# A change to a kernel

A Trainium2 kernel in raw Bass. Each change is traced through the code before it is run; then its result is given, and at the end why.

## The inputs

From the reference program:

~~~python
kernel_name = 'mk_gnn_preln_d1_gnn_r8_3109e3'
_drawn_inputs = setup_inputs
def setup_inputs(seed: int=0):
    np.random.seed(seed)
    _w = jnp.asarray
    def _rec_inputs():
        import jax
        import jax.numpy as jnp
        _gk = jax.random.key(seed)
        x = -0.0003713 + 1 * jax.random.normal(jax.random.fold_in(_gk, 1), (6250, 256), jnp.float32)
        _s = jax.random.randint(jax.random.fold_in(_gk, 2), (100000,), 0, 6250, jnp.int32)
        _d = jax.random.randint(jax.random.fold_in(_gk, 3), (100000,), 0, 6250, jnp.int32)
        _loop = jnp.arange(6250, dtype=jnp.int32)
        src = jnp.concatenate([_s, _d, _loop])
        dst = jnp.concatenate([_d, _s, _loop])
        _o = jnp.argsort(dst, stable=True)
        src = src[_o]
        dst = dst[_o]
        edge_attr_65 = 0.000166551 + 1.00014 * jax.random.normal(jax.random.fold_in(_gk, 11), (206250, 65), jnp.float32)
        return (x, src, dst, edge_attr_65)
    x, src, dst, edge_attr_65 = _rec_inputs()
    def _L0_gnn_setup():
        import jax, jax.numpy as jnp
        import numpy as np
        N_NODES = 6250
        N_EDGES = 100000
        D = 256
        F_EDGE = 64
        LN_EPS = 1e-05
        key = jax.random.key(seed)
        ks = jax.random.split(key, 12)
        s = 0.05
        return {'x': jax.random.normal(ks[0], (N_NODES, D), jnp.float32), 'edge_index': jax.random.randint(ks[1], (2, N_EDGES), 0, N_NODES, jnp.int64), 'edge_attr': jax.random.normal(ks[2], (N_EDGES, F_EDGE + 1), jnp.float32), 'W_e1': jax.random.normal(ks[3], (D, F_EDGE), jnp.float32) * s, 'b_e1': jnp.zeros((D,), jnp.float32), 'W_e2': jax.random.normal(ks[4], (D, D), jnp.float32) * s, 'b_e2': jnp.zeros((D,), jnp.float32), 'W_le': jax.random.normal(ks[5], (D, D), jnp.float32) * s, 'b_le': jnp.zeros((D,), jnp.float32), 'W_g1': jax.random.normal(ks[6], (D, D), jnp.float32) * s, 'b_g1': jnp.zeros((D,), jnp.float32), 'ln_g': jnp.ones((D,), jnp.float32), 'ln_b': jnp.zeros((D,), jnp.float32), 'W_g2': jax.random.normal(ks[7], (D, D), jnp.float32) * s, 'b_g2': jnp.zeros((D,), jnp.float32)}
    _L0_gnn_all = _L0_gnn_setup()
    _L0_gnn_in = {k: v for k, v in _L0_gnn_all.items() if k in ('W_e1', 'b_e1', 'W_e2', 'b_e2', 'W_le', 'b_le', 'W_g1', 'b_g1', 'ln_g', 'ln_b', 'W_g2', 'b_g2')}
    del _L0_gnn_all
    return {'x': x, 'src': src, 'dst': dst, 'edge_attr_65': edge_attr_65, 'L0_gnn_W_e1': _L0_gnn_in['W_e1'], 'L0_gnn_b_e1': _L0_gnn_in['b_e1'], 'L0_gnn_W_e2': _L0_gnn_in['W_e2'], 'L0_gnn_b_e2': _L0_gnn_in['b_e2'], 'L0_gnn_W_le': _L0_gnn_in['W_le'], 'L0_gnn_b_le': _L0_gnn_in['b_le'], 'L0_gnn_W_g1': _L0_gnn_in['W_g1'], 'L0_gnn_b_g1': _L0_gnn_in['b_g1'], 'L0_gnn_ln_g': _L0_gnn_in['ln_g'], 'L0_gnn_ln_b': _L0_gnn_in['ln_b'], 'L0_gnn_W_g2': _L0_gnn_in['W_g2'], 'L0_gnn_b_g2': _L0_gnn_in['b_g2']}
def setup_inputs(seed=0):
    import zlib
    import numpy as np
    out = dict(_drawn_inputs(seed))
    spreads = {'L0_gnn_b_e1': (0.0, 2.0),
     'L0_gnn_b_e2': (0.0, 0.445),
     'L0_gnn_b_le': (0.0, 0.1),
     'L0_gnn_b_g1': (0.0, 2.0),
     'L0_gnn_ln_g': (1.0, 0.2),
     'L0_gnn_ln_b': (0.0, 0.1),
     'L0_gnn_b_g2': (0.0, 0.1)}
    factors = {'edge_attr_65': 4.079, 'L0_gnn_W_e1': 4.893}
    for name, (base, spread) in spreads.items():
        noise = np.random.default_rng([zlib.crc32(name.encode()), seed]).standard_normal(out[name].shape)
        drawn = base * np.exp(spread * noise) if base else spread * noise
        out[name] = jnp.asarray(drawn.astype(out[name].dtype))
    for name, factor in factors.items():
        out[name] = (out[name] * factor).astype(out[name].dtype)
    return out
~~~

## The kernel

This version passes the check below. Parts that the changes do not touch are left out, as marked.

~~~python
import concourse.bass as bass
from concourse import mybir
from contextlib import ExitStack
F32 = mybir.dt.float32
F32R = mybir.dt.float32r
I32 = mybir.dt.int32
ALU = mybir.AluOpType
ACT = mybir.ActivationFunctionType
AX = mybir.AxisListType
N = 6250
E = 206250
D = 256
F = 64
EPS = 1e-05
P = 128
NT = 49
NP = NT * P
LAST = N - (NT - 1) * P
ST = 125
NS = E // ST
TILES = (E + P - 1) // P
FULL = E // P
TAIL = E - FULL * P
UNITS = TILES // 4
GU = 7
# ... lines 26 to 36 stand in the diff
LATE = 8
FIRST = 8
ASIDE = 4
COUNT = 12
OWN = 9
HOLD = 2
NXT = 3
TILE_AFTER = {g: 6 * ((g - 3) // GU) + (g - 3) % GU for g in range(3, GROUPS) if (g - 3) % GU < GU - 1}
NEED = 8
NODE_GROUPS = [(4 * g, min(4, NT - 4 * g)) for g in range((NT + 3) // 4)]
def gnn(nc, x, src, dst, src_m, dst_m, pol_m, pol, first, attrT, attr_m, W_e1T, b_e1, b_e1r, W_e2, b_e2, W_leT, b_le,
        W_g1T, b_g1, ln_g, ln_b, W_g2T, b_g2, out):
    ctx = ExitStack()
    with ctx:
        tables = nc.dram_tensor("gather_table", [NP, D], F32, kind="Internal").ap()
        aggd = nc.dram_tensor("aggregate_table", [NP + P, D], F32, kind="Internal").ap()
        def sb(name, shape, dt=F32, c=ctx):
            return c.enter_context(nc.sbuf_tensor(name, shape, dt))
        def sem(name, c=ctx):
            return c.enter_context(nc.semaphore(name))
        bank = [ctx.enter_context(nc.psum_tensor(f"bank{i}", [P, 512], F32)) for i in range(8)]
        ident = sb("ident", [P, P])
        ones = sb("ones", [P, P])
# ... lines 60 to 66 stand in the diff
        onr = sb("onr", [P, P], F32R)
        eps = sb("eps", [P, 1])
        sidx = sb("sidx", [P, TILES], I32)
        slot = sb("slot", [P, TILES])
        gt = sb("gt", [P, TILES])
        base = sb("base", [P, GROUPS])
        base_i = sb("base_i", [1, GROUPS], I32)
        flag_i = sb("flag_i", [1, 1], I32)
        b1 = sb("b1", [P, 2])
        wc = sb("wc", [P, 2, D])
        c2 = sb("c2", [P, D])
        ble = sb("ble", [P, D])
        lng = sb("lng", [P, 2])
        lnb = sb("lnb", [P, 2])
        wg1 = sb("wg1", [P, 2, D])
        wg2 = sb("wg2", [P, 2, D])
        st = sb("st", [P, NT, 6])
        mv = sb("mv", [P, NT, 2])
        rs = sb("rs", [P, NT])
# ... lines 86 to 93 stand in the diff
            iota_i = sb("iota_i", [P, P], I32, c)
            dst_i = sb("dst_i", [P, TILES], I32, c)
            first_i = sb("first_i", [P, GROUPS], I32, c)
            need_i = sb("need_i", [P, NEED, GU], I32, c)
            need = sb("need", [P, GROUPS], F32, c)
            low2 = sb("low2", [P, 5], F32, c)
            bad = sb("bad", [P, 1], F32, c)
            s_w = sem("s_w", c)
            s_i = sem("s_i", c)
            s_m = sem("s_m", c)
            s_io = sem("s_io", c)
            s_z = sem("s_zp", c)
            s_c = sem("s_c", c)
            s_v = sem("s_v", c)
            s_bad = sem("s_bad", c)
# ... lines 109 to 115 stand in the diff
                (wle[:, :, :], W_leT.rearrange("(k p) n -> p k n", p=P)),
                (bg1[:, :], b_g1[None, :]),
                (lng[:, :], ln_g),
                (lnb[:, :], ln_b),
                (bg2[:, :], b_g2[None, :]),
            ]
            edges = [
                (dst_i[:, 0:FULL], dst_m), (dst_i[0:TAIL, FULL:TILES], dst[FULL * P:E][:, None]),
                (sidx[:, 0:FULL], src_m), (sidx[0:TAIL, FULL:TILES], src[FULL * P:E][:, None]),
                (gt[:, 0:FULL], pol_m), (gt[0:TAIL, FULL:TILES], pol[FULL * P:E][:, None]),
                (first_i[:, :], first[None, :].broadcast_to([P, GROUPS])),
            ]
            def weights(eng):
                for dst_ap, src_ap in loads:
                    eng.dma_start(dst_ap, src_ap).then_inc(s_w, 16)
            def indices(eng):
                eng.wait_ge(s_z, 3)
                for dst_ap, src_ap in edges:
                    eng.dma_start(dst_ap, src_ap).then_inc(s_i, 16)
            def gpsimd(eng):
                eng.memset(dst_i[:, FULL:TILES], 2 * NP).then_inc(s_z, 1)
                eng.memset(sidx[:, FULL:TILES], 0).then_inc(s_z, 1)
                eng.memset(gt[:, FULL:TILES], 0.0).then_inc(s_z, 1)
                eng.memset(ones[:, :], 1.0).then_inc(s_m, 1)
                eng.memset(onr[:, :].bitcast(F32), 1.0).then_inc(s_m, 1)
# ... lines 141 to 151 stand in the diff
                for k in range(2):
                    for m in range(2):
                        eng.matmul(bank[0][:, D * k:D * k + D], we2[:, m, P * k:P * k + P], wle[:, m, :],
                                   start=(m == 0), stop=(m == 1))
                for m in range(2):
                    last = eng.matmul(bank[1][:, 0:D], be2[:, m:m + 1].broadcast_to([P, P]), wle[:, m, :],
                                      start=(m == 0), stop=(m == 1))
# ... lines 159 to 165 stand in the diff
                n[0] += 1
                ins.then_inc(s_v, 1)
                eng.wait_ge(s_v, n[0])
            def vector(eng):
# ... lines 170 to 190 stand in the diff
                yield
            def slots_and_gates(eng):
                w = 4 * GU
                m = FULL // w
                sv = slot[:, 0:m * w].rearrange("p (g k) -> p g k", k=w)
                bv = base[:, 0:m].rearrange("p (g k) -> p g k", k=1).broadcast_to([P, m, w])
                eng.wait_ge(s_i, 16 * len(edges))
                eng.tensor_copy(base[:, :], first_i[:, :])
                link(eng, eng.tensor_copy(slot[:, :], dst_i[:, :]))
                link(eng, eng.tensor_scalar(base[:, :], base[:, :], float(TOP), None, ALU.min))
                yield
                eng.tensor_copy(base_i[:, :], base[0:1, :])
                eng.tensor_tensor(sv, bv, sv, ALU.subtract)
                eng.tensor_scalar(slot[:, m * w:TILES], slot[:, m * w:TILES], -1.0, base[:, m:m + 1],
                                  ALU.mult, ALU.add).then_inc(s_sl, 1)
                yield
                link(eng, eng.tensor_scalar(gt[:, :], gt[:, :], 0.0, 1.0, ALU.max, ALU.min))
                yield
                link(eng, eng.tensor_scalar(gt[:, :], gt[:, :], 0.01, None, ALU.add))
                yield
            def aside(eng):
                eng.memset(low2[:, :], 0.0)
                eng.tensor_copy(need[:, 3:GROUPS], need_i[:, :, :].rearrange("p a b -> p (a b)")[:, 0:GROUPS - 3])
                yield
                link(eng, eng.tensor_copy(g1r[0:1, :], bg1[:, :]))
                eng.tensor_tensor(g1r[32:33, :], bg1[:, :], g1r[0:1, :].bitcast(F32), ALU.subtract)
                yield
                link(eng, eng.tensor_copy(g2r[0:1, :], bg2[:, :]))
                eng.tensor_tensor(g2r[32:33, :], bg2[:, :], g2r[0:1, :].bitcast(F32), ALU.subtract).then_inc(s_gb, 1)
                yield
                eng.tensor_reduce(low2[:, 0:1], slot[:, 0:FULL], axis=AX.X, op=ALU.max)
                yield
                link(eng, eng.tensor_tensor(need[:, 3:GROUPS], base[:, 3:GROUPS], need[:, 3:GROUPS], ALU.subtract))
                eng.tensor_reduce(low2[:, 4:5], need[:, 3:GROUPS], axis=AX.X, op=ALU.min)
                yield
                eng.tensor_reduce(low2[:, 1:2], slot[:, 0:FULL], axis=AX.X, op=ALU.min)
                yield
                eng.tensor_copy(low2[0:TAIL, 2:3], slot[0:TAIL, FULL:TILES])
                link(eng, eng.tensor_copy(low2[0:TAIL, 3:4], slot[0:TAIL, FULL:TILES]))
                yield
                link(eng, eng.tensor_scalar(low2[:, 0:4:2], low2[:, 0:4:2], 0.0, None, ALU.is_gt))
                eng.tensor_scalar(low2[:, 4:5], low2[:, 4:5], 0.0, None, ALU.is_lt)
                link(eng, eng.tensor_scalar(low2[:, 1:4:2], low2[:, 1:4:2], float(1 - P), None, ALU.is_lt))
                eng.tensor_reduce(bad[:, 0:1], low2[:, :], axis=AX.X, op=ALU.max).then_inc(s_bad, 1)
                yield
# ... lines 236 to 238 left out
            return {"weights": weights, "indices": indices, "gpsimd": gpsimd, "fuse": fuse, "count_bad": count_bad,
                    "vector": vector, "edges": slots_and_gates, "aside": aside, "flag": flag, "s_i": s_i, "n_i": 16 * len(edges), "s_w": s_w,
                    "n_w": 16 * len(loads)}
        s_x = [sem(f"s_x{i}") for i in range(len(NODE_GROUPS))]
        def nodes(c, tag, s_o1, s_o, again, cx):
# ... lines 244 to 259 left out
            def loads(eng):
# ... lines 261 to 267 left out
            def stores(eng):
                for g, (t, n) in enumerate(NODE_GROUPS):
                    eng.wait_ge(s_hb, g + 1)
                    eng.dma_start(tables[t * P:(t + n) * P, :].rearrange("(t p) d -> p t d", p=P),
                                  x_sb[:, t:t + n, :]).then_inc(s_o1 if g < FIRST else s_o, 16)
                    yield g
            def vector(eng):
# ... lines 275 to 282 left out
                for s in range(G + 1):
                    if s < G:
                        t, n = NODE_GROUPS[s]
                        eng.wait_ge(s_x[s], 16 * (again + 1))
                        for k in range(t, t + n):
                            last = eng.bn_stats(st[:, k, :], x_sb[:, k, :])
                        last.then_inc(s_st, 1)
                        eng.wait_ge(s_st, s + 1)
                        for k in range(t, t + n):
                            last = eng.bn_aggr(mv[:, k, :], st[:, k, :])
                        last.then_inc(s_ag, 1)
# ... lines 294 to 297 left out
                    yield s
            def scalar(eng):
                def evacuate(g):
                    t, n = NODE_GROUPS[g]
                    eng.wait_ge(s_t, g + 1)
                    for k in range(2):
                        last = eng.copy(aggT[:, k, t * P:(t + n) * P], bank[4 + 2 * (g % 2) + k][:, 0:n * P])
                    last.then_inc(s_e, 1)
                eng.wait_ge(s_id, 3)
                def root(g):
                    t, n = NODE_GROUPS[g]
                    eng.wait_ge(s_ag, g + 1)
                    eng.activation(rs[:, t:t + n], mv[:, t:t + n, 1], ACT.Sqrt, bias=eps[:, 0:1]).then_inc(s_sq, 1)
                root(0)
                for g, (t, n) in enumerate(NODE_GROUPS):
# ... lines 313 to 318 left out
                    for j in range(n):
                        last = eng.activation(h[:, g % 2, j, :], x_sb[:, t + j, :], ACT.Relu,
                                              bias=nb[:, t + j:t + j + 1], scale=rs[:, t + j:t + j + 1])
                    last.then_inc(s_h, 1)
# ... lines 323 to 326 left out
                    yield g
                for g in range(G - HOLD - 1, G):
                    evacuate(g)
            def gpsimd(eng):
# ... lines 331 to 336 left out
                for g, (t, n) in enumerate(NODE_GROUPS):
                    eng.wait_ge(s_h, g + 1)
                    for j in range(n):
                        last = eng.tensor_tensor(x_sb[:, t + j, :], h[:, g % 2, j, :], ble[:, :], ALU.add)
                    last.then_inc(s_hb, 1)
                    yield g
            def tensor(eng):
                eng.wait_ge(s_id, 3)
                for g, (t, n) in enumerate(NODE_GROUPS):
# ... lines 346 to 348 left out
                    for j in range(n):
                        for k in range(2):
                            last = eng.transpose(bank[4 + 2 * (g % 2) + k][:, j * P:j * P + P],
                                                 h[:, g % 2, j, k * P:k * P + P], ident[:, :])
                    last.then_inc(s_t, 1)
                    yield g
            return {"loads": loads, "stores": stores, "vector": vector, "scalar": scalar, "gpsimd": gpsimd,
                    "tensor": tensor, "h": h, "s_e": s_e, "s_hb": s_hb, "s_id": s_id}
        s_oa = sem("s_oa")
        s_o1 = sem("s_o1")
        s_wg = sem("s_wg")
        s_wt = sem("s_wt")
        s_sl = sem("s_sl")
# ... lines 362 to 395 stand in the diff
                b = nodes(c, "b", s_ob, s_ob, 1, c)
                block = c.enter_context(nc.Block())
                @block.sync
                def _(eng):
                    eng.wait_ge(n_o, 16 * NT)
                    b["loads"](eng)
                    for _ in b["stores"](eng):
                        pass
                    eng.wait_ge(s_ob, 16 * len(NODE_GROUPS))
                @block.scalar
                def _(eng):
                    for _ in b["scalar"](eng):
                        pass
                @block.gpsimd
                def _(eng):
                    for _ in b["gpsimd"](eng):
                        pass
                @block.tensor
                def _(eng):
                    for _ in b["tensor"](eng):
                        pass
                @block.vector
                def _(eng):
                    eng.wait_ge(n_o, 16 * NT)
                    for _ in b["vector"](eng):
                        pass
        def edge_path():
            with ExitStack() as c:
                a = setup(c)
                mhl = sb("mhl", [P, 2, 4, 2, D], F32R, c)
                mh = mhl[:, :, :, 0, :]
# ... lines 427 to 433 stand in the diff
                agw = sb("agw", [P, 2, D], F32, c)
                hn = sb("hn", [P, 2, D], F32, c)
                rt = sb("rt", [P, 2, 2, P], F32, c)
                hx = sb("hx", [P, NX, 4, D], F32, c)
                r_hx = [sem(f"r_hx{i}", c) for i in range(4 * NX)]
                r_hh = sem("r_hh", c)
                r_l2 = sem("r_l2", c)
                r_sd = sem("r_sd", c)
                r_t = sem("r_t", c)
                r_mh = sem("r_mh", c)
                r_ml = sem("r_ml", c)
                r_oh = sem("r_oh", c)
# ... lines 446 to 460 left out
                LA = [bank[0], bank[1]]
                LB = [bank[2], bank[3], bank[4], bank[5]]
                SG = [bank[6], bank[7]]
                def after(t):
                    return min(GU * (t // 6) + t % 6 + 3, GROUPS - 1)
                def home(t):
                    return LA[0] if t == NT - 1 else SG[after(t) % 2]
# ... lines 468 to 473 left out
                def _(eng):
# ... lines 475 to 477 left out
                        eng.dma_start(xt[0:rows(t), t % NXT, :], x[t * P:t * P + rows(t), :]).then_inc(n_x[t % NXT], 16)
                    def store(t):
                        eng.wait_ge(n_y, t + 1)
                        eng.dma_start(out[t * P:t * P + rows(t), :], xt[0:rows(t), t % NXT, :]).then_inc(n_o, 16)
                    b["loads"](eng)
                    a["weights"](eng)
                    load_raw(eng, 0)
                    load_raw(eng, 1)
                    for g in b["stores"](eng):
                        if g == EDGES:
                            a["indices"](eng)
# ... lines 489 to 509 stand in the diff
                                x_load(done + 1)
                            store(done - 1)
                    for t in range(done, NT):
                        if t >= 1 and t + 2 < NT:
                            x_load(t + 2)
                        store(t)
                @block.gpsimd
                def _(eng):
                    a["gpsimd"](eng)
                    for _ in b["gpsimd"](eng):
                        pass
                    eng.wait_ge(a["s_i"], a["n_i"])
                    eng.wait_ge(s_o1, 16 * FIRST)
                    eng.wait_ge(s_oa, 16 * (len(NODE_GROUPS) - FIRST))
                    for u in range(UNITS):
                        if u >= NX and u % NW == 0:
                            eng.wait_ge(r_t, 2 * (u + NW - 1 - NX) + 2)
                        if u >= LEAD:
                            eng.wait_ge(r_l2, 2 * (u - LEAD) + 2)
                        for j in range(4):
                            t = 4 * u + j
                            eng.indirect_dma_start(out=hx[:, u % NX, j, :], out_offset=None, in_=tables,
                                                   in_offset=bass.IndirectOffsetOnAxis(ap=sidx[:, t:t + 1], axis=0)
                                                   ).then_inc(r_hx[t % (4 * NX)], 16)
                @block.scalar
                def _(eng):
# ... lines 536 to 544 stand in the diff
                            eng.copy(LB[(2 * u + q) % 4][:, :].rearrange("p (j n) -> p j n", j=2),
                                     c2[:, :].rearrange("p (a n) -> p a n", a=1).broadcast_to([P, 2, D])).then_inc(r_sd, 1)
                    def message_high(u, q):
                        if u >= 2:
                            eng.wait_ge(r_sg, u - 1)
                        eng.wait_ge(r_t, 2 * u + q + 1)
                        eng.activation(mh[:, u % 2, 2 * q:2 * q + 2, :],
                                       LB[(2 * u + q) % 4][:, :].rearrange("p (j n) -> p j n", j=2),
                                       ACT.Relu).then_inc(r_mh, 1)
                    def window_out(g):
                        eng.wait_ge(r_sg, min(GU * g + GU, UNITS))
                        if g >= 2:
                            eng.wait_ge(r_tr, g - 1)
                        eng.copy(agw[:, g % 2, :], SG[g % 2][:, 0:D]).then_inc(r_ev, 1)
                    def root(t):
                        eng.wait_ge(n_ag, t + 1)
                        eng.activation(rs[:, t:t + 1], mv[:, t:t + 1, 1], ACT.Sqrt, bias=eps[:, 0:1]).then_inc(n_sq, 1)
                    def lift(t):
                        eng.wait_ge(n_tu, t + 1)
                        if t == 0:
                            eng.wait_ge(a["s_w"], a["n_w"])
                        if t >= 2:
                            eng.wait_ge(n_dn, t - 1)
                        for k in range(2):
                            last = eng.activation(rt[:, t % 2, k, :], home(t)[:, D + k * P:D + k * P + P], ACT.Relu,
                                                  bias=lnb[:, k:k + 1], scale=lng[:, k:k + 1])
                        last.then_inc(n_rt, 1)
# ... lines 572 to 592 stand in the diff
                        message_high(u, 1)
                        if u % GU == 0 and u >= GU:
                            window_out(u // GU - 1)
                        if u % GU == 4 and t is not None:
                            root(t)
                    root(NT - 3)
                    window_out(GROUPS - 1)
                    lift(NT - 3)
                    root(NT - 2)
                    root(NT - 1)
                    lift(NT - 2)
                    lift(NT - 1)
                @block.vector
                def _(eng):
# ... lines 607 to 613 left out
                    def total(u, q):
                        eng.wait_ge(r_l2, 2 * u + q + 1)
                        for j in range(2):
# ... lines 617 to 619 left out
                            last = eng.scalar_tensor_tensor(out=b, in0=b, scalar=gt[:, t:t + 1],
                                                            in1=hx[:, u % NX, 2 * q + j, :],
                                                            op0=ALU.mult, op1=ALU.add)
                        last.then_inc(r_t, 1)
                    def message_low(u):
                        if u >= 2:
                            eng.wait_ge(r_sg, u - 1)
                        for q in range(2):
                            eng.wait_ge(r_mh, 2 * u + q + 1)
                            eng.scalar_tensor_tensor(out=ml[:, u % 2, 2 * q:2 * q + 2, :],
# ... lines 630 to 632 left out
                                                     op0=ALU.max, op1=ALU.subtract).then_inc(r_ml, 1)
# ... lines 634 to 650 left out
                        eng.wait_ge(n_sq, t + 1)
                        eng.reciprocal(rs[:, t:t + 1], rs[:, t:t + 1]).then_inc(n_rs, 1)
                    def norm(t):
                        eng.wait_ge(n_rs, t + 1)
                        if t >= 2:
                            eng.wait_ge(n_tu, t - 1)
                        eng.tensor_scalar(hn[:, t % 2, :], home(t)[:, 0:D], mv[:, t, 0:1], rs[:, t:t + 1],
                                          ALU.subtract, ALU.mult).then_inc(n_hn, 1)
                    def finish(t):
                        eng.wait_ge(n_dn, t + 1)
                        eng.wait_ge(n_x[t % NXT], 16 * (t // NXT + 1))
# ... lines 662 to 683 stand in the diff
                        t = TILE_AFTER.get(u // GU - 1)
                        if u % GU == 4 and t is not None:
                            stats(t)
                        if u % GU == 5 and t is not None:
                            norm(t)
                        total(u, 0)
                        if u % GU == 4 and t is not None:
                            moments(t)
                        total(u, 1)
# ... lines 693 to 700 stand in the diff
                            invert(t)
                        if u % GU == 2 and u >= GU:
                            window_add(u // GU - 1)
                        if u >= ASIDE:
                            next(aside, None)
                        if u == COUNT + 1:
                            a["flag"](eng)
                    stats(NT - 3)
                    moments(NT - 3)
                    window_add(GROUPS - 1)
                    invert(NT - 3)
                    norm(NT - 3)
                    for t in (NT - 2, NT - 1):
                        stats(t)
                        moments(t)
                    for t in (NT - 2, NT - 1):
                        invert(t)
                        norm(t)
                    finish(NT - 3)
                    finish(NT - 2)
                    finish(NT - 1)
                @block.tensor
# ... lines 723 to 742 stand in the diff
                            seeded = u >= 2
                            if seeded:
                                eng.wait_ge(r_sd, seeds(u) + q + 1)
                            else:
# ... lines 747 to 755 stand in the diff
                        g = u // GU
                        eng.wait_ge(r_ml, 2 * u + 2)
                        if u % GU == 0 and g - 2 in TILE_AFTER:
                            eng.wait_ge(n_y, TILE_AFTER[g - 2] + 1)
                        elif u % GU == 0 and g >= 2:
                            eng.wait_ge(r_ad, g - 1)
                        if u == 2 * GU:
                            eng.wait_ge(s_fl, 1)
                        ends = u % GU == GU - 1 or u == UNITS - 1
                        for j in range(4):
                            for i in range(2):
                                last = eng.matmul(SG[g % 2][:, 0:D], oh[:, u % 3, j, :], mhl[:, u % 2, j, i, :],
                                                  start=(u % GU == 0 and j == 0 and i == 0), stop=(ends and j == 3 and i == 1))
                        last.then_inc(r_sg, 1)
                    def window_turn(g):
                        eng.wait_ge(r_ev, g + 1)
                        for k in range(2):
                            last = eng.transpose(SG[g % 2][:, D + k * P:D + k * P + P], agw[:, g % 2, k * P:k * P + P], ident[:, :])
                        last.then_inc(r_tr, 1)
                    def up(t, k):
# ... lines 776 to 781 left out
                        last = eng.matmul(home(t)[:, 0:D], aggT[:, k, t * P:t * P + P], wg1[:, k, :], start=False, stop=(k == 1))
                        if k == 1:
                            last.then_inc(n_up, 1)
                    def turn(t):
                        eng.wait_ge(n_hn, t + 1)
                        for k in range(2):
                            last = eng.transpose(home(t)[:, D + k * P:D + k * P + P], hn[:, t % 2, k * P:k * P + P], ident[:, :])
                        last.then_inc(n_tu, 1)
                    def down(t, k):
# ... lines 791 to 793 left out
                        last = eng.matmul(home(t)[:, 0:D], rt[:, t % 2, k, :], wg2[:, k, :], start=False, stop=(k == 1))
                        if k == 1:
                            last.then_inc(n_dn, 1)
# ... lines 797 to 801 left out
                    for u in range(UNITS):
                        t = TILE_AFTER.get(u // GU - 1)
                        if u % GU == 0 and u // GU - 2 in TILE_AFTER:
                            down(TILE_AFTER[u // GU - 2], 1)
                        second_layer(u)
                        if u + 2 < UNITS:
# ... lines 808 to 810 left out
                        if u % GU == 1 and u >= GU:
                            window_turn(u // GU - 1)
                        if u % GU == 3 and t is not None:
                            up(t, 0)
                            up(t, 1)
                        if u % GU == 5 and t is not None:
                            turn(t)
                        if u % GU == 6 and t is not None:
# ... lines 819 to 821 left out
                    segment(UNITS - 1)
# ... lines 823 to 834 left out
        def general_path(tag):
            with ExitStack() as c:
                zz = sb(f"zz{tag}", [P, 2, D], F32, c)
                raw = sb(f"raw{tag}", [F, ST], F32, c)
# ... lines 839 to 895 left out
                with nc.Fori(0, NS) as i:
# ... lines 897 to 907 left out
                    with nc.Block() as block:
                        @block.sync
                        def _(eng):
                            e0 = i * ST
                            eng.dma_start(raw[:, :], attrT[1:1 + F, bass.ds(e0, ST)]).then_inc(sl, 16)
                            eng.dma_start(pl[:, :], pol[bass.ds(e0, ST)][:, None]).then_inc(sl, 16)
                            eng.dma_start(si[:, :], src[bass.ds(e0, ST)][:, None]).then_inc(sl, 16)
                            eng.dma_start(di[:, :], dst[bass.ds(e0, ST)][:, None]).then_inc(sl, 16)
                            eng.dma_start(dbi[:, :], dst[bass.ds(e0, ST)][None, :].broadcast_to([ST, ST])).then_inc(sl, 16)
# ... lines 917 to 927 left out
                        def _(eng):
                            eng.wait_ge(sl, 80)
                            for k in range(2):
                                last = eng.matmul(bank[k][:, 0:ST], w1[0:F, k * P:k * P + P], raw[:, :], start=True, stop=True)
                            last.then_inc(s_l1, 1)
                            eng.wait_ge(s_hid, 1)
                            for k in range(2):
                                eng.matmul(bank[2][0:ST, 0:D], hid[:, k, :], wc[:, k, :], start=(k == 0), stop=False)
# ... lines 936 to 939 left out
                        def _(eng):
                            eng.wait_ge(s_l1, 1)
                            for k in range(2):
                                last = eng.activation(hid[:, k, :], bank[k][:, 0:ST], ACT.Relu, bias=b1[:, k:k + 1])
                            last.then_inc(s_hid, 1)
                        @block.vector
                        def _(eng):
                            n = [0]
                            def link(ins):
                                n[0] += 1
                                ins.then_inc(s_v, 1)
                                eng.wait_ge(s_v, n[0])
                            eng.wait_ge(sl, 80)
                            link(eng.tensor_scalar(gate[:, :], pl[:, :], 0.0, 1.0, ALU.max, ALU.min))
                            link(eng.tensor_scalar(gate[:, :], gate[:, :], 0.01, None, ALU.add))
                            link(eng.tensor_copy(df[:, :], di[:, :]))
                            link(eng.tensor_copy(dbf[:, :], dbi[:, :]))
                            link(eng.tensor_scalar(eq[:, :], dbf[:, :], df[:, 0:1], None, ALU.is_equal))
                            link(eng.tensor_tensor(lm[:, :], eq[:, :], low[0:ST, 0:ST], ALU.mult))
                            link(eng.tensor_reduce(cnt[:, :], lm[:, :], axis=AX.X, op=ALU.max))
                            link(eng.tensor_tensor(dl[:, :], tr[0:ST, :], df[:, :], ALU.subtract))
                            link(eng.tensor_tensor(dup[:, :], dl[:, :], cnt[:, :], ALU.mult))
                            link(eng.tensor_tensor(tf[:, :], dup[:, :], df[:, :], ALU.add))
                            link(eng.tensor_copy(ti[:, :], tf[:, :]))
                            eng.wait_ge(s_l2, 1)
                            eng.wait_ge(sg, 16)
                            link(eng.scalar_tensor_tensor(out=msg[:, :], in0=bank[2][0:ST, 0:D], scalar=gate[:, 0:1],
# ... lines 967 to 974 left out
                with nc.Block() as block:
# ... lines 976 to 982 left out
                    def _(eng):
                        for t in range(NT):
# ... lines 985 to 987 left out
                            for k in range(2):
                                last = eng.transpose(bank[t % 2][:, k * P:k * P + P], ag[:, t % 2, k * P:k * P + P], ident[:, :])
                            last.then_inc(s_at, 1)
# ... lines 991 to 997 left out
        def node_update():
            with ExitStack() as c:
# ... lines 1000 to 1027 left out
                def _(eng):
                    for t in range(NT):
# ... lines 1030 to 1038 left out
                        for k in range(2):
                            last = eng.transpose(bank[1][:, k * P:k * P + P], hn[:, k * P:k * P + P], ident[:, :])
                        last.then_inc(u_tu, 1)
# ... lines 1042 to 1048 left out
                def _(eng):
                    for t in range(NT):
                        eng.wait_ge(u_ag, t + 1)
                        eng.activation(rs[:, t:t + 1], mv[:, t:t + 1, 1], ACT.Sqrt, bias=eps[:, 0:1]).then_inc(u_sq, 1)
# ... lines 1053 to 1055 left out
                        for k in range(2):
                            last = eng.activation(rt[:, k, :], bank[1][:, k * P:k * P + P], ACT.Relu,
                                                  bias=lnb[:, k:k + 1], scale=lng[:, k:k + 1])
                        last.then_inc(u_rt, 1)
                @block.vector
                def _(eng):
                    for t in range(NT):
# ... lines 1063 to 1072 left out
                        eng.tensor_scalar(hn[:, :], bank[0][:, 0:D], mv[:, t, 0:1], rs[:, t:t + 1],
                                          ALU.subtract, ALU.mult).then_inc(u_hn, 1)
# ... lines 1075 to 1082 left out
        with early:
            edge_path()
        crowded = nc.values_load(flag_i[0:1, 0:1], min_val=0, max_val=P)
        with nc.If(crowded > 0):
            nodes_again()
            general_path("b")
            node_update()
        stored()
def kernel(**inputs):
    import numpy as _np
    import concourse.bacc as _bacc
    from concourse import mybir as _mybir
    from concourse.bass_utils import run_bass_kernel_spmd as _run
    w = {k: _np.asarray(v) for k, v in inputs.items()}
# ... lines 1097 to 1103 stand in the diff
        ("pol_m", w["edge_attr_65"][:FULL * P, 0].reshape(FULL, P).T), ("pol", w["edge_attr_65"][:, 0]),
        ("first", w["dst"][::GE]),
        ("attrT", _np.ascontiguousarray(w["edge_attr_65"].T)), ("attr_m", attr_m),
        ("W_e1T", _np.ascontiguousarray(w[p + "W_e1"].T)), ("b_e1", w[p + "b_e1"].reshape(2, P).T), ("b_e1r", w[p + "b_e1"]),
        ("W_e2", w[p + "W_e2"]), ("b_e2", w[p + "b_e2"].reshape(2, P).T),
        ("W_leT", _np.ascontiguousarray(w[p + "W_le"].T)), ("b_le", w[p + "b_le"]),
        ("W_g1T", _np.ascontiguousarray(w[p + "W_g1"].T)), ("b_g1", w[p + "b_g1"]),
        ("ln_g", w[p + "ln_g"].reshape(2, P).T), ("ln_b", w[p + "ln_b"].reshape(2, P).T),
        ("W_g2T", _np.ascontiguousarray(w[p + "W_g2"].T)), ("b_g2", w[p + "b_g2"]),
    ]
    nc = _bacc.Bacc("TRN2", target_bir_lowering=False, num_devices=1)
# ... lines 1115 to 1123 left out
~~~

## The check

Each version is built for the chip and then run in the instruction-level simulator with its race detector on. The run must end, and the outputs must be finite and agree with the reference within bounds. A version can fail by a data race, a semaphore race, a deadlock, NaN or inf, wrong values, a read of memory that it has not written, or a refusal by the build. The simulator fills memory that was never written with NaN and refuses most reads of bytes that still belong to an earlier tile.

## Change 1, to the kernel above

~~~diff
--- before.py
+++ after.py
@@ -26,11 +26,10 @@
 GROUPS = (UNITS + GU - 1) // GU
 GE = GU * 4 * P
 TOP = NP - P
-NR = 6
+NR = 8
 NX = 4
 NW = 1
 LEAD = 3
-NM = 4
 FUSE = 7
 SPLIT = 9
 EDGES = 1
@@ -60,7 +59,6 @@
         iota = sb("iota", [P, P])
         aggT = sb("aggT", [P, 2, NP])
         w1 = sb("w1", [P, D])
-        w1r = sb("w1r", [P, 2, D], F32R)
         c2r = sb("c2r", [P, D], F32R)
         g1r = sb("g1r", [P, D], F32R)
         g2r = sb("g2r", [P, D], F32R)
@@ -86,8 +84,6 @@
         def setup(c):
             we2 = sb("we2", [P, 2, D], F32, c)
             wle = sb("wle", [P, 2, D], F32, c)
-            btmp = sb("btmp", [P, D], F32, c)
-            btmr = sb("btmr", [P, D], F32R, c)
             bg1 = sb("bg1", [1, D], F32, c)
             bg2 = sb("bg2", [1, D], F32, c)
             be2 = sb("be2", [P, 2], F32, c)
@@ -109,7 +105,6 @@
             s_f = sem("s_f", c)
             loads = [
                 (w1[0:F, :], W_e1T), (w1[F:P, :], W_e1T),
-                (btmp[0:1, :], b_e1r[None, :]), (btmp[32:33, :], b_e1r[None, :]),
                 (b1[:, :], b_e1),
                 (we2[:, :, :], W_e2.rearrange("(k p) n -> p k n", p=P)),
                 (be2[:, :], b_e2),
@@ -141,11 +136,10 @@
                 eng.memset(c2r[:, :].bitcast(F32), 0.0).then_inc(s_m, 1)
                 eng.memset(g1r[:, :].bitcast(F32), 0.0).then_inc(s_m, 1)
                 eng.memset(g2r[:, :].bitcast(F32), 0.0).then_inc(s_m, 1)
-                eng.memset(w1r[:, 1, :].bitcast(F32), 0.0).then_inc(s_m, 1)
                 eng.iota(iota_i[:, :], pattern=[[1, P]], base=0, channel_multiplier=0).then_inc(s_io, 1)
                 eng.iota(need_i[:, :, :], pattern=[[6 * P, NEED], [P, GU]], base=0, channel_multiplier=0).then_inc(s_io, 1)
                 eng.wait_ge(s_z, 3)
-                eng.wait_ge(s_m, 6)
+                eng.wait_ge(s_m, 5)
                 eng.wait_ge(s_io, 2)
             def fuse(eng):
                 eng.wait_ge(s_w, 16 * len(loads))
@@ -159,7 +153,7 @@
                 last.then_inc(s_c, 1)
             def count_bad(eng):
                 eng.wait_ge(s_bad, 1)
-                eng.wait_ge(s_m, 6)
+                eng.wait_ge(s_m, 5)
                 eng.matmul(bank[6][0:1, D:D + 1], bad[:, 0:1], ones[:, 0:1], start=True, stop=True).then_inc(s_f, 1)
             n = [0]
             def link(eng, ins):
@@ -170,21 +164,13 @@
                 eng.wait_ge(s_io, 2)
                 eng.tensor_scalar(iota[:, :], iota_i[:, :], -1.0, None, ALU.mult)
                 yield
-                eng.wait_ge(s_w, 16 * len(loads))
-                eng.wait_ge(s_m, 6)
-                eng.tensor_copy(w1r[0:F, 0, :], w1[0:F, :])
-                eng.tensor_copy(w1r[F:P, 1, :], w1[F:P, :])
-                eng.tensor_copy(w1r[0:1, 1, :], btmp[0:1, :])
-                link(eng, eng.tensor_copy(btmr[32:33, :], btmp[32:33, :]))
-                yield
-                eng.tensor_tensor(w1r[F:P, 0, :], w1[F:P, :], w1r[F:P, 1, :].bitcast(F32), ALU.subtract)
-                eng.tensor_tensor(w1r[32:33, 1, :], btmp[32:33, :], btmr[32:33, :].bitcast(F32),
-                                  ALU.subtract).then_inc(s_wt, 1)
+                yield
                 yield
                 eng.wait_ge(s_c, 1)
                 eng.tensor_copy(wc[:, :, :], bank[0][:, :].rearrange("p (k n) -> p k n", k=2))
                 link(eng, eng.tensor_copy(c2[:, :], bank[1][:, 0:D]))
                 yield
+                eng.wait_ge(s_m, 5)
                 link(eng, eng.tensor_copy(c2r[0:1, :], c2[0:1, :]))
                 eng.tensor_tensor(c2r[32:33, :], c2[0:1, :], c2r[0:1, :].bitcast(F32),
                                   ALU.subtract).then_inc(s_wt, 1)
@@ -362,34 +348,14 @@
         s_gb = sem("s_gb")
         s_fl = sem("s_fl")
         r_load = [sem(f"r_load{i}") for i in range(NR)]
-        r_one = sem("r_one")
-        r_rh = sem("r_rh")
-        r_rl = sem("r_rl")
         r_l1 = sem("r_l1")
         n_o = sem("n_o")
         early = ExitStack()
-        raw = sb("raw", [P, NR, 512], F32, early)
-        rhi = sb("rhi", [P, NM, 512], F32R, early)
-        rlo = sb("rlo", [P, NM, 512], F32R, early)
-        def part(u):
-            return raw[:, u % NR, :]
+        raw = sb("raw", [P, NR, 256], F32, early)
         def loaded(eng, u):
-            eng.wait_ge(r_load[u % NR], 32 * (u // NR + 1))
-        def load_half(eng, u, r):
-            eng.dma_start(raw[r:r + F, u % NR, :], attr_m[u, :, :]).then_inc(r_load[u % NR], 16)
+            eng.wait_ge(r_load[u % NR], 16 * (u // NR + 1))
         def load_raw(eng, u):
-            load_half(eng, u, 0)
-            load_half(eng, u, F)
-        def raw_high(eng, u):
-            loaded(eng, u)
-            if u >= NM:
-                eng.wait_ge(r_l1, 2 * (u - NM) + 2)
-            eng.copy(rhi[:, u % NM, :], part(u)).then_inc(r_rh, 1)
-        def raw_low(eng, u):
-            loaded(eng, u)
-            eng.wait_ge(r_rh, u + 1)
-            eng.tensor_tensor(rlo[F:P, u % NM, :], part(u)[F:P], rhi[F:P, u % NM, :].bitcast(F32),
-                              ALU.subtract).then_inc(r_rl, 1)
+            eng.dma_start(raw[:, u % NR, :], attr_m[u, :, :]).then_inc(r_load[u % NR], 16)
         def nodes_again():
             with ExitStack() as c:
                 s_ob = sem("s_ob", c)
@@ -427,7 +393,7 @@
                 ml = mhl[:, :, :, 1, :]
                 with ExitStack() as cx:
                     b = nodes(c, "a", s_o1, s_oa, 0, cx)
-                hh = sb("hh", [P, 2, 2, 512], F32, c)
+                hh = sb("hh", [P, 2, 2, 2, D], F32, c)
                 oh = sb("oh", [P, 3, 4, P], F32R, c)
                 xt = sb("xt", [P, NXT, D], F32, c)
                 sb("apart", [P, D], F32, c)
@@ -489,21 +455,18 @@
                         if g == LATE:
                             load_raw(eng, 2)
                             load_raw(eng, 3)
-                    load_raw(eng, 4)
-                    load_raw(eng, 5)
+                    for u in range(4, NR):
+                        load_raw(eng, u)
                     eng.dma_start(wg1[:, :, :], W_g1T.rearrange("(k p) n -> p k n", p=P)).then_inc(s_wg, 16)
                     eng.dma_start(wg2[:, :, :], W_g2T.rearrange("(k p) n -> p k n", p=P)).then_inc(s_wg, 16)
                     eng.wait_ge(s_o1, 16 * FIRST)
                     for t in range(NXT):
                         x_load(t)
-                    place = {GU * g + 24: t for g, t in TILE_AFTER.items()}
+                    place = {GU * g + 27: t for g, t in TILE_AFTER.items()}
                     done = 0
                     for n in range(NR, UNITS):
-                        eng.wait_ge(r_rl, n - NR + 1)
-                        load_half(eng, n, 0)
-                        if n > NR + 3:
-                            eng.wait_ge(r_t, 2 * (n - NR - 2) + 1)
-                        load_half(eng, n, F)
+                        eng.wait_ge(r_l1, 2 * (n - NR) + 2)
+                        load_raw(eng, n)
                         if n in place:
                             done = place[n] + 1
                             if done >= 2:
@@ -536,9 +499,12 @@
                     def hidden_high(u):
                         if u >= 2:
                             eng.wait_ge(r_l2, 2 * (u - 2) + 2)
-                        for k in range(2):
-                            eng.wait_ge(r_l1, 2 * u + k + 1)
-                            eng.activation(hh[:, u % 2, k, :], LA[k][:, :], ACT.Relu).then_inc(r_hh, 1)
+                        for q in range(2):
+                            eng.wait_ge(r_l1, 2 * u + q + 1)
+                            for k in range(2):
+                                last = eng.activation(hh[:, u % 2, q, k, :], LA[q][:, D * k:D * k + D], ACT.Relu,
+                                                      bias=b1[:, k:k + 1])
+                            last.then_inc(r_hh, 1)
                     def seed(u):
                         eng.wait_ge(r_ml, 2 * (u - 2) + 2)
                         for q in range(2):
@@ -572,21 +538,17 @@
                     eng.wait_ge(b["s_id"], 1)
                     eng.activation(rs[:, NT - 1:NT], eps[:, :], ACT.Sqrt)
                     for g in b["scalar"](eng):
-                        if g == SPLIT:
-                            for u in range(2):
-                                raw_high(eng, u)
+                        pass
+                    eng.wait_ge(a["s_w"], a["n_w"])
                     eng.wait_ge(s_o1, 16 * FIRST)
                     hidden_high(0)
-                    raw_high(eng, 2)
-                    eng.wait_ge(s_wt, 2)
+                    eng.wait_ge(s_wt, 1)
                     for u in range(UNITS):
                         if u + 1 < UNITS:
                             hidden_high(u + 1)
                         t = TILE_AFTER.get(u // GU - 1)
                         if u % GU == 6 and t is not None:
                             lift(t)
-                        if u + 3 < UNITS:
-                            raw_high(eng, u + 3)
                         if 1 <= u < UNITS - 1:
                             seed(u + 1)
                         message_high(u, 0)
@@ -662,22 +624,18 @@
                         r = rows(t)
                         eng.tensor_tensor(xt[0:r, t % NXT, :], home(t)[0:r, 0:D], xt[0:r, t % NXT, :],
                                           ALU.add).then_inc(n_y, 1)
-                    eng.memset(rlo[0:F, :, :].bitcast(F32), 1.0).then_inc(r_one, 1)
                     own = a["vector"](eng)
                     for step in b["vector"](eng):
                         if OWN <= step < OWN + 3:
                             next(own)
                     for _ in own:
                         pass
-                    raw_low(eng, 0)
-                    raw_low(eng, 1)
                     own = a["edges"](eng)
                     next(own)
                     next(own)
                     aside = a["aside"](eng)
                     for _ in own:
                         pass
-                    raw_low(eng, 2)
                     eng.wait_ge(s_sl, 1)
                     onehot(0)
                     for u in range(UNITS):
@@ -693,8 +651,6 @@
                         if u % GU == 0 and u // GU - 2 in TILE_AFTER:
                             finish(TILE_AFTER[u // GU - 2])
                         message_low(u)
-                        if u + 3 < UNITS:
-                            raw_low(eng, u + 3)
                         if u + 1 < UNITS:
                             onehot(u + 1)
                         if u % GU == 4 and t is not None:
@@ -723,20 +679,19 @@
                 def _(eng):
                     c2w = c2r[:, :].rearrange("p (a n) -> p a n", a=1).broadcast_to([P, 2, D])
                     def first_layer(u):
-                        eng.wait_ge(r_rl, u + 1)
                         if u == 0:
-                            eng.wait_ge(r_one, 1)
                             eng.wait_ge(s_wt, 1)
+                        loaded(eng, u)
+                        if u >= 1:
+                            eng.wait_ge(r_hh, 2 * (u - 1) + 2)
                         for k in range(2):
-                            if u >= 1:
-                                eng.wait_ge(r_hh, 2 * (u - 1) + k + 1)
-                            eng.matmul(LA[k][:, :], w1r[:, 0, k * P:k * P + P], rhi[:, u % NM, :], start=True, stop=False)
-                            eng.matmul(LA[k][:, :], w1r[:, 1, k * P:k * P + P], rlo[:, u % NM, :],
-                                       start=False, stop=True).then_inc(r_l1, 1)
+                            for h in range(2):
+                                last = eng.matmul(LA[h][:, D * k:D * k + D], w1[F * h:F * h + F, k * P:k * P + P],
+                                                  raw[F * h:F * h + F, u % NR, :], start=True, stop=True)
+                                if k == 1:
+                                    last.then_inc(r_l1, 1)
                     def second_layer(u):
                         eng.wait_ge(r_hh, 2 * u + 2)
-                        if u == 0:
-                            eng.wait_ge(s_wt, 2)
                         if u == 1:
                             eng.wait_ge(b["s_e"], len(NODE_GROUPS))
                         for q in range(2):
@@ -747,9 +702,8 @@
                                 eng.matmul(LB[(2 * u + q) % 4][:, :], onr[:, :], c2w, start=True, stop=False)
                             for j in range(2):
                                 o = LB[(2 * u + q) % 4][:, D * j:D * j + D]
-                                e0 = (2 * q + j) * P
                                 for k in range(2):
-                                    last = eng.matmul(o, hh[:, u % 2, k, e0:e0 + P], wc[:, k, :],
+                                    last = eng.matmul(o, hh[:, u % 2, q, k, j * P:j * P + P], wc[:, k, :],
                                                       start=False, stop=(j == 1 and k == 1), skip_group_check=seeded)
                             last.then_inc(r_l2, 1)
                     def segment(u):
@@ -1097,7 +1051,7 @@
     p = "L0_gnn_"
     wide = _np.zeros((F, UNITS * 512), _np.float32)
     wide[:, :E] = w["edge_attr_65"][:, 1:].T
-    attr_m = wide.reshape(F, UNITS, 512).transpose(1, 0, 2)
+    attr_m = wide.reshape(F, UNITS, 2, 256).transpose(1, 2, 0, 3).reshape(UNITS, P, 256)
     data = [
         ("x", w["x"]), ("src", w["src"]), ("dst", w["dst"]),
         ("src_m", w["src"][:FULL * P].reshape(FULL, P).T), ("dst_m", w["dst"][:FULL * P].reshape(FULL, P).T),
~~~

### Trace

1. Hunks in order.
- Constants: NR goes from 6 to 8 and NM is dropped.
- `w1r`, `btmp` and `btmr` are dropped, with two entries of `loads`. The `s_m` total goes from 6 to 5.
- `vector` in setup loses the w1r work, its `s_w` wait and one `s_wt` increment. An `s_m` wait moves before c2r.
- `raw` becomes [P,8,256]. `rhi`, `rlo`, `r_one`, `r_rh`, `r_rl`, `raw_high` and `raw_low` go. Each unit is one DMA.
- `hh` becomes [P,2,2,2,D].
- Sync loads wait on `r_l1`, and `place` uses 27.
- Scalar: `hidden_high` takes bias b1. The `raw_high` calls go, and an `s_w` wait is added.
- Vector: the `rlo` memset and all `raw_low` calls go.
- Tensor: `first_layer` becomes F32 matmuls on 64-row halves. `second_layer` indexes `hh` by q.
- Host: `attr_m` becomes [UNITS,P,256].

2. Host layout. TILES = 1612 and UNITS = 403. `reshape(F, UNITS, 2, 256).transpose(1, 2, 0, 3)` puts feature f of half h at row 64h+f. Half h holds edges 256h to 256h+255. The old column was (2q+j)*128 = 256q+128j, and the new one is half q, column j*P. These agree. 403*512 = 206336 covers E, and the padding is zero.

3. First layer operands. `w1[F*h:F*h+F, ...]` and `raw[F*h:F*h+F, ...]` both start at partition 0 or 64, with F32 on both sides, 64 rows and 256 output columns. Could two row tiles meet in one bank? Half 0 writes only LA[0] and half 1 only LA[1], so the two row tiles use different banks. `start=True` at k=1 clears bits and not data, and k=0 was a finished group. The Trainium skill's PSUM page supports that. Closed.

4. Does the `r_l1` count fit? At k=1, h=0 gives 2u+1 and h=1 gives 2u+2. Matmuls complete in program order (the Trainium skill's TensorE page), so 2u+1 covers both writes of LA[0]. `hidden_high` waits for 2u+q+1 and reads LA[q], which matches. `first_layer(u)` waits for `r_hh` at 2u, which covers both reads of unit u-1. For u=1 that is 2, which `hidden_high(0)` gives.

5. Banks 0 and 1 also hold the fused product. The old wait on `r_rl` covered its evacuation. Now `s_wt` ≥ 1 comes only from the c2r subtraction, after the wc copy and the linked c2 copy. PE waits for it in `first_layer(0)`, and so wc, c2r and the memset onr (through vector's `s_m` wait) are ready. Scalar waits `s_wt` 1 before the first seed reads c2. For w1, `fuse` waits `s_w` on PE and its `s_c` leads to `s_wt`. For bg1 and bg2 on vector, `s_c` carries the same order. b1 on scalar has the new `s_w` wait. The five remaining memsets (ones, onr, c2r, g1r, g2r) give 5. Three yields still precede the `s_c` wait.

6. Raw ring. Unit 8 reuses slot 0 after `r_l1` ≥ 2, when unit 0's matmuls have completed. `r_load[0]` is then 16, already awaited by PE, and goes to 32. Unit 402 uses slot 2, waits for `r_l1` 790, and its semaphore target is 16*51. No two loads are in flight on one semaphore.

7. Can sync stall? For g=3, n=48 calls `store(0)`, whose `finish(0)` runs at u=35, while `r_l1` of unit 40 was already met. The last place hit is g=53, n=398, t=43: it calls `x_load(45)` and `store(43)`. `finish(43)` is at u=385, and n=398 already needed unit 390. The tail then does `x_load(46)` and `store(44)`. `finish(45)` at u=399 needs `x_load(45)`, which was issued. No cycle.

8. `hh` holds 2*2*2*256*4 = 8192 bytes, the same as before. Slot u%2 is rewritten after `r_l2` of u-2. What lay at these bytes? `with ExitStack() as cx: b = nodes(c, "a", ..., cx)` closes before `hh`, `oh`, `xt` and the rest are allocated, so they take the bytes of what `nodes` put in cx. The allocation lines are left out. A size check helps: aggT 50176, sidx, slot and gt 19344, dst_i 6448, mhl 16384, x_sb about 50176, old raw 12288, rhi and rlo 16384, hx 16384, hh 8192, oh 6144, h 8192, with weights and tables on top, exceed the roughly 208 KiB usable. So x_sb almost certainly shares bytes. Scalar's `eng.wait_ge(s_o1, 16 * FIRST)` before `hidden_high(0)` has no other printed purpose than freeing bytes that stores read.

9. Who guards `oh`, which follows `hh` and spans 8192 to 14336 of the overlay? With x_sb first, that is tiles 8 to 13, read by the stores of groups 2 and 3. With h first it is tiles 0 to 5. Both lie within the eight groups counted by `s_o1`. In the old vector stream, `raw_low(eng, 2)` stood before `onehot(0)` and waited for `r_rh` ≥ 3. The third `r_rh` came from `raw_high(eng, 2)` on scalar, placed after `eng.wait_ge(s_o1, 16 * FIRST)`. That chain ordered the `oh` write after the store DMAs.

10. Does anything replace it? Vector now passes `s_c`, `s_m`, `s_i` and `s_sl` before `onehot(0)`. `s_c` comes from `fuse` on PE, which does not know of store completion. `s_i` counts index loads issued after group 1's store. The Trainium skill's DMA page says nothing orders separate DMAs except the completion semaphore, so index arrival says nothing of the stores. `s_sl` is vector's own. Issuing a store or adding on GpSimd (`s_hb`) is not completion of its read. The first vector wait directly on a scalar increment made after scalar's `s_o1` wait is `r_mh`, later than `onehot(0)` and `onehot(1)`. The body of `onehot` is left out: seven lines hold a slot wait, a loop of four compares and an increment, with little room for an `s_o1` wait. It cannot be confirmed.

11. The remaining vector writes do not need the removed chain: `ml` lies in `mhl`, allocated before cx, and `total` follows `r_l2`, which follows scalar's `s_o1` wait.

12. Weighing. Arithmetic, counts, the raw ring and PSUM hold. The riskiest access is `onehot(0)` writing `oh` over x_sb bytes that a store DMA may still read, since the removed `raw_high`/`raw_low` pair carried the only visible order. The forecast is a data race, with doubt left by the unprinted allocation and `onehot` lines.

Verdict before the run: it fails with a data race (chance of passing: 30 in 100).

### Result

The version failed with a data race.

~~~text
RaceCondition: Single-core race (core 0)
WRITE(oh) without proper synchronization with prior op READ(x_sba) that updates s_o1 to 48, but this WRITE only waited on s_o1 >= 32. The prior op is SDMA packets on HWDGE queue of SP (qSPDynamicHW) engines 0,1,2,3,4,5,6,7,8,9,10,11,12,13,14,15 (#35 on engine 0).
Prior Instruction I-92 :  SP DMACopy wait:S[s_hba]>=3 out=[dt.float32@gather_table_set+262144:[[256, 128], [32768, 4], [1, 256]]] in=[dt.float32@x_sba_set+2048:[[12544, 128], [256, 4], [1, 256]]] queue=qSPDynamicHW mode=Copy oob_is_err=True cce_op=AluOpType.bypass single_packet=False ant_dge_precooked=True  update:S[s_o1]+=16
Current Instruction I-14088 : DVE TensorTensor wait:S[s_sl]>=1 out=[dt.float32r@oh_set:[[1536, 128], [1, 512]]] in=[dt.float32@iota_set:[[128, 128], [0, 4], [1, 128]], dt.float32@slot_set:[[1612, 128], [1, 4], [0, 128]]] op=AluOpType.is_equal  update:S[r_oh]++1
~~~

## Trying a fix

Steps 8 to 10 found it: `onehot(0)` (I-14088) writes `oh` over `x_sba` tiles 8 to 11, which group 2's store (I-92, `s_o1` to 48) reads, while vector is ordered only after `s_o1` >= 32. Vector needs its own full wait before `onehot(0)`, its first overlay write.

~~~diff
--- before.py
+++ after.py
@@ -638,4 +638,5 @@
                         pass
                     eng.wait_ge(s_sl, 1)
+                    eng.wait_ge(s_o1, 16 * FIRST)
                     onehot(0)
                     for u in range(UNITS):
~~~

Eight stores raise `s_o1` to 128, so the wait covers tiles 0 to 31 and with them all of `oh`. The stores depend on node work that vector has already issued, so no cycle arises, and no bytes or increments are added. Scalar, sync and GpSimd already wait before their overlay writes. The remaining risk is a second lost order in left-out lines, or a wrong value that the race hid; both seem small. Chance of passing: 88 in 100.

The patched version passed the check.

The run confirms that vector's own wait for all eight stores clears the race; the patched version was not run on a chip. It cures the fault and restores the former order.

"over `x_sba` tiles 8 to 11" is too wide: the write has 512 elements per partition, two tiles, likely 8 and 9. The overlay layout rests on left-out lines.

## Why change 1 failed

The deciding rule is that a compute engine knows a store DMA of the sync queue to be done with its bytes only through a full completion increment: the store's own, or that of a later DMA of the same queue on the same DMA engines. Before the change, the `r_rh` wait in `raw_low(eng, 2)` carried scalar's full `s_o1` wait to vector. A chip is exposed too: a one-hot written before the store has read its source would put wrong rows in `gather_table`. How often that would happen is not run.

The trace in hindsight. The forecast was right, by the real cause: steps 9 and 10 named the lost chain, and step 9 named group 2.

Step 10 has three false statements.
- "index arrival says nothing of the stores": within one queue of one DMA engine, a later packet's write comes after an earlier packet's read. Its premise, "nothing orders separate DMAs except the completion semaphore", is too wide for the same reason. The checker credits two stores, likely by that path, which is still short of group 2.
- "later than `onehot(0)` and `onehot(1)`": `message_low(0)`, with its `r_mh` wait, precedes `onehot(1)`, and `total(0, 0)` waits on `r_l2` sooner.
- "a loop of four compares": the message shows one TensorTensor with a count of 4.

Steps 8 to 10 rested on left-out allocation and `onehot` lines. The result settles both doubts: `oh` overlaps `x_sba`, and `onehot` holds no sufficient `s_o1` wait.

To carry over. When a change deletes a producer and consumer pair between two engines, check what else their semaphore ordered, here the reuse of bytes that earlier store DMAs still read. The full completion of the sync-queue DMAs that read the reused bytes must still be ordered before each other engine's first write to them, by the engine's own wait or through another engine's semaphore.
